# A change to a kernel

A Trainium2 kernel in Tile for eight cores. Each change is traced through the code before it is run; then its result is given, and at the end why.

## The inputs

From the reference program:

~~~python
kernel_name = 'mk_adj_preln_d4_adj_r2_9f3f6d'
~~~

The reference program's inputs, by name, type and shape, before any split over the cores:

~~~text
x: bfloat16 [8, 1024, 64]
adj: bfloat16 [1024, 1024]
L0_gnn_H: bfloat16 [1024, 64]
L0_gnn_W: bfloat16 [64, 64]
L0_gnn_W_ind: bfloat16 [64, 64]
L0_gnn_a_node: bfloat16 [64]
L0_gnn_a_gn: bfloat16 [64]
L0_gnn_a_ge: bfloat16 [64]
L0_gnn_fcW: bfloat16 [64, 128]
L0_gnn_fcb: bfloat16 [128]
L0_gnn_av: bfloat16 [128]
L1_gnn_W: bfloat16 [64, 64]
L1_gnn_a: bfloat16 [128]
L2_gnn_net_params: bfloat16 [8192]
L3_gnn_Wh: bfloat16 [8, 64, 128]
L3_gnn_bh: bfloat16 [8, 128]
L3_gnn_W_out: bfloat16 [1024, 64]
L3_gnn_b_out: bfloat16 [64]
~~~

## The kernel

This version passes the check below. Parts that the changes do not touch are left out, as marked.

~~~python
import ml_dtypes
import numpy as np
import concourse.bass as bass
import concourse.tile as tile
from concourse import mybir
from contextlib import ExitStack
F32 = mybir.dt.float32
BF = mybir.dt.bfloat16
I32 = mybir.dt.int32
I16 = mybir.dt.int16
ALU = mybir.AluOpType
ACT = mybir.ActivationFunctionType
# ... lines 13 to 17 left out
def bc(ap, n):
    return ap.unsqueeze(len(ap.shape)).broadcast_to(list(ap.shape) + [n])
def bmid(ap, n):
    return ap.unsqueeze(1).broadcast_to([ap.shape[0], n, ap.shape[1]])
def exact(tc, ins, c):
    nc = tc.nc
    V, S, G, T, D = nc.vector, nc.scalar, nc.gpsimd, nc.tensor, nc.sync
    xin, X, mine, adjT, idb, idf, wcat, fcb, fcbb = (c[k] for k in ("xin", "X", "mine", "adjT", "idb", "idf", "wcat", "fcb", "fcbb"))
    with ExitStack() as es:
# ... lines 27 to 30 left out
        def psA(shape, dt=F32):
            return pa.tile(shape, dt, name="xa", tag="a")
# ... lines 33 to 43 left out
        V.tensor_copy(out=X[:], in_=xin[:])
# ... lines 45 to 90 left out
        def attend(score, vals, o):
            for t in range(8):
# ... lines 93 to 102 left out
                pT = sb2([128, 8, 128], BF, "pT")
# ... lines 104 to 122 left out
        ps = mm2(wcat[:, 65:66].broadcast_to([64, 64]), hT, 64)
        lg = sb([64, 1024], F32, "lg")
        S.copy(out=lg[:], in_=ps[:])
        V.scalar_tensor_tensor(out=lg[:], in0=lg[:], scalar=0.2, in1=lg[:], op0=ALU.mult, op1=ALU.max)
        mb = sb([64, 1024], F32, "mb")
        V.tensor_tensor(out=lg[:], in0=lg[:], in1=c["mT"], op=ALU.mult)
        V.tensor_scalar(out=mb[:], in0=c["mT"], scalar1=1.0e9, scalar2=-1.0e9, op0=ALU.mult, op1=ALU.add)
        V.tensor_tensor(out=lg[:], in0=lg[:], in1=mb[:], op=ALU.add)
        mx = sb([64, 1], F32, "mx")
        V.reduce_max(out=mx[:], in_=lg[:], axis=AX.X)
        V.tensor_scalar(out=mx[:], in0=mx[:], scalar1=-1.0, scalar2=None, op0=ALU.mult)
        al = sb([64, 1024], BF, "al")
        De = sb([64, 1], F32, "De")
        S.activation(out=al[:], in_=lg[:], func=ACT.Exp, bias=mx[:], accum_out=De[:])
        V.reciprocal(out=De[:], in_=De[:])
        ps = psB([128, 8, 64], BF)
# ... lines 139 to 141 left out
        V.tensor_copy(out=aln[:], in_=ps[:])
        ps = psB([64, 64])
# ... lines 144 to 146 left out
        V.tensor_scalar(out=ha[:, 1, :], in0=ps[:], scalar1=De[:], scalar2=None, op0=ALU.mult)
        aggx = sb([64, 64], BF, "aggx")
        V.tensor_copy(out=aggx[:], in_=ha[:, 1, :])
        he = sb([64, 64], F32, "he")
        elu(ha[:, 0, :], ha[:, 1, :], he[:])
        ps = psB([64, 2, 64])
# ... lines 153 to 155 left out
        V.tensor_copy(out=haT[:], in_=ps[:])
        ps = psB([128, 64])
        T.matmul(ps[:], lhsT=c["fcW"][:], rhs=haT[:, 0, :], start=True, stop=True)
        th = sb([128, 64], BF, "th")
        S.activation(out=th[:], in_=ps[:], func=ACT.Tanh, bias=fcb[:, 0:1])
        ps = psB([64, 2])
# ... lines 162 to 164 left out
        V.tensor_copy(out=sg[:], in_=ps[:])
        ps = psB([128, 2, 64])
# ... lines 167 to 169 left out
        V.tensor_copy(out=sgb[:], in_=ps[:])
        cf = sb([128, 8, 64], F32, "cf")
        V.tensor_tensor(out=cf[:], in0=c["mk"], in1=bmid(sgb[:, 0, :], 8), op=ALU.mult)
        be = sb([128, 8, 64], F32, "be")
        V.tensor_scalar(out=be[:], in0=c["mk"], scalar1=1.0e9, scalar2=-1.0e9, op0=ALU.mult, op1=ALU.add)
        V.tensor_tensor(out=cf[:], in0=cf[:], in1=be[:], op=ALU.add)
        m8 = sb([128, 8], F32, "m8")
        V.reduce_max(out=m8[:], in_=cf[:], axis=AX.X)
        V.tensor_tensor(out=cf[:], in0=cf[:], in1=bc(m8[:], 64), op=ALU.subtract)
        S.activation(out=cf[:], in_=cf[:], func=ACT.Exp)
        V.reduce_sum(out=m8[:], in_=cf[:], axis=AX.X)
        V.reciprocal(out=m8[:], in_=m8[:])
        V.tensor_tensor(out=cf[:], in0=cf[:], in1=bc(m8[:], 64), op=ALU.mult)
        V.tensor_tensor(out=be[:], in0=bmid(sgb[:, 1, :], 8), in1=bc(gn[:], 64), op=ALU.add)
        S.activation(out=be[:], in_=be[:], func=ACT.Tanh, scale=0.5)
        V.tensor_scalar(out=be[:], in0=be[:], scalar1=0.5, scalar2=0.5, op0=ALU.mult, op1=ALU.add)
# ... lines 186 to 207 left out
        V.tensor_copy(out=pb16[:], in_=pair[:])
# ... lines 209 to 218 left out
        V.tensor_tensor(out=ci[:], in0=s2[:, 0, :], in1=s2[:, 1, :], op=ALU.subtract)
        S.activation(out=ci[:], in_=ci[:], func=ACT.Tanh, scale=0.5)
        V.tensor_scalar(out=ci[:], in0=ci[:], scalar1=0.5, scalar2=0.5, op0=ALU.mult, op1=ALU.add)
        V.tensor_tensor(out=X[:], in0=X[:], in1=pair[:, 1], op=ALU.add)
        df = sb([128, 8, 64], F32, "df")
        V.tensor_tensor(out=df[:], in0=pair[:, 0], in1=pair[:, 1], op=ALU.subtract)
        V.tensor_tensor(out=df[:], in0=df[:], in1=bc(ci[:], 64), op=ALU.mult)
        V.tensor_tensor(out=X[:], in0=X[:], in1=df[:], op=ALU.add)
# ... lines 227 to 234 left out
        ps = mm2(c["w1c"][:, 65:66].broadcast_to([64, 128]), hT)
        e2b = sb([128, 8, 128], F32, "e2b")
        S.copy(out=e2b[:].rearrange("p a b -> p (a b)"), in_=ps[:])
# ... lines 238 to 250 left out
        V.tensor_tensor(out=X[:], in0=X[:], in1=df[:], op=ALU.add)
# ... lines 252 to 268 left out
        V.tensor_copy(out=hT3[:], in_=transp(h)[:])
        h3 = sb([128, 8, 64], BF, "h3")
        V.tensor_copy(out=h3[:], in_=h[:])
# ... lines 272 to 291 left out
        h2 = sb([128, 8, 64], BF, "h2")
        ps = psB([128, 8, 64])
# ... lines 294 to 296 left out
        V.tensor_copy(out=h2[:], in_=ps[:])
        h2T = transp(h2)
        attend(scores(h2T, h2T), h2, o1)
        V.tensor_tensor(out=o1[:], in0=o1[:], in1=bmid(c["bof"][:], 8), op=ALU.add)
        V.scalar_tensor_tensor(out=o1[:], in0=o1[:], scalar=0.01, in1=o1[:], op0=ALU.mult, op1=ALU.max)
        V.tensor_tensor(out=mine[:], in0=X[:], in1=o1[:], op=ALU.add)
def kernel(tc, ins, outs):
    nc = tc.nc
    V, S, G, T, D = nc.vector, nc.scalar, nc.gpsimd, nc.tensor, nc.sync
    out = outs[0]
    with ExitStack() as es:
# ... lines 308 to 326 left out
        S.dma_start(out=con[:], in_=c1[:, :])
        idb = con[:, 0:128]
        trib = con[:, 128:256]
# ... lines 330 to 340 left out
        S.dma_start(out=wcat[:, 66:130], in_=ins["L0_gnn_W_ind"][:, :])
        S.dma_start(out=Hn[:], in_=ins["L0_gnn_H"].rearrange("(p t) e -> p t e", t=8))
# ... lines 343 to 347 left out
        G.dma_start(out=fcW[:], in_=ins["L0_gnn_fcW"][:, :])
        fcbb = cp.tile([128, 2], BF, name="fcbb")
        G.dma_start(out=fcbb[:, 0:1], in_=ins["L0_gnn_fcb"].rearrange("(p o) -> p o", o=1))
        G.dma_start(out=fcbb[:, 1:2], in_=ins["L0_gnn_av"].rearrange("(p o) -> p o", o=1))
# ... lines 352 to 363 left out
        for g2 in range(2):
# ... lines 365 to 371 left out
        for g2 in range(2):
            gr = slice(g2 * 64, g2 * 64 + 64)
# ... lines 374 to 385 left out
        G.tensor_copy(out=idf[:], in_=idb)
        nidb = cp.tile([128, 128], BF, name="nidb")
        G.tensor_scalar(out=nidb[:], in0=idb, scalar1=-1.0, scalar2=None, op0=ALU.mult)
        zrow = cp.tile([1, 512], BF, name="zrow")
        G.memset(zrow[:], 0.0)
        X = cp.tile([128, 8, 64], F32, name="X")
        adjn_v = adjn[:].rearrange("p t (m s) -> p t s m", s=8)
        adjT = cp.tile([128, 8, 1024], BF, name="adjT")
        def center(src, dt, st=None):
# ... lines 395 to 400 left out
            def half_c(hf):
                V.scalar_tensor_tensor(out=xc[:, hf], in0=src[:, hf], scalar=2.0, in1=bc(mn[:, hf], 64), op0=ALU.mult, op1=ALU.subtract)
# ... lines 403 to 405 left out
            half_c(slice(0, 4))
            V.tensor_tensor(out=dd[:], in0=dd[:], in1=dd[:], op=ALU.mult)
            V.tensor_scalar(out=vv[:], in0=vv[:], scalar1=4.0 / 64, scalar2=4e-5, op0=ALU.mult, op1=ALU.add)
            half_c(slice(4, 8))
            V.tensor_tensor(out=vv[:], in0=vv[:], in1=dd[:], op=ALU.add)
            def rstd(*fill):
                fill = list(fill)
                def gap():
                    if fill:
                        fill.pop(0)()
                gap()
                V.tensor_scalar(out=y[:].bitcast(I32), in0=vv[:].bitcast(I32), scalar1=-0.5, scalar2=float(0x5F3759DF), op0=ALU.mult, op1=ALU.add)
                for _ in range(2):
                    gap()
                    V.tensor_tensor(out=u[:], in0=y[:], in1=y[:], op=ALU.mult)
                    gap()
                    V.scalar_tensor_tensor(out=u[:], in0=u[:], scalar=-0.5, in1=vv[:], op0=ALU.mult, op1=ALU.mult)
                    gap()
                    V.scalar_tensor_tensor(out=y[:], in0=u[:], scalar=1.5, in1=y[:], op0=ALU.add, op1=ALU.mult)
                while fill:
                    gap()
            return xc, y, rstd
        def norm_bound(ps, col, name):
            T.matmul(ps[:], lhsT=col.broadcast_to([64, 128]), rhs=col, start=True, stop=True)
            b = cp.tile([128, 1], F32, name=name)
            def first():
                V.tensor_scalar(out=b[:], in0=ps[:], scalar1=66.0, scalar2=None, op0=ALU.mult)
                G.tensor_tensor(out=b[:], in0=b[:], in1=half[:], op=ALU.pow)
            return b, first, lambda: V.tensor_scalar(out=b[:], in0=b[:], scalar1=-1.0, scalar2=None, op0=ALU.mult)
        def transp(pool, src, hf, o, E, relu=True):
            ps = pool([64, 512], BF)
            for i in range(4):
                T.transpose(ps[:, i * 128 : (i + 1) * 128], src[:, hf * 4 + i, :], idb)
            sl = slice(hf * 512, hf * 512 + 512)
            if E is S:
                S.activation(out=o[:, sl], in_=ps[:], func=ACT.Relu if relu else ACT.Copy)
# ... lines 442 to 451 left out
        def psA(shape, dt=F32):
            return pa.tile(shape, dt, name="psa", tag="a")
# ... lines 454 to 461 left out
        def adjT_mm(tm):
            ps = (psT if tm % 2 == 0 else psB)([128, 8, 128], BF)
            for t in range(8):
                T.transpose(ps[:, t, :], adjn_v[:, t, tm, :], idb)
            return ps
        def adjT_ev(tm, ps):
            (S.copy if tm % 2 == 0 else V.tensor_copy)(out=adjT[:, tm, :].rearrange("p (t n) -> p t n", t=8), in_=ps[:])
# ... lines 469 to 474 left out
        G.tensor_copy(out=wcat[:, 0:64], in_=w0[:])
        def warm(n):
            ps = psG([128, 512])
            for i in range(n):
                T.matmul(ps[:], lhsT=onesb[:], rhs=onesb[:].unsqueeze(1).broadcast_to([128, 4, 128]), start=True, stop=True)
        psw = psQ([64, 64], BF)
        T.transpose(psw[:], w0[:], idb[:64, :64])
        hT = w2.tile([64, 1024], BF, name="hT0", tag="hT")
        xc, y, rstd = center(xin, BF)
        transp(psB, xc, 0, hT, S)
        w0T = cp.tile([64, 64], BF, name="w0T")
        V.tensor_copy(out=w0T[:], in_=psw[:])
        psw = psQ([64, 2])
        T.matmul(psw[:], lhsT=w0T[:], rhs=avec[:, 0:2], start=True, stop=True)
        V.tensor_copy(out=wcat[:, 64:66], in_=psw[:])
# ... lines 490 to 495 left out
        rstd(
# ... lines 497 to 510 left out
        tqs = [(slice(0, 3), 3), (slice(3, 6), 3), (slice(6, 8), 2)]
        pw_ = []
        for tt, n in tqs:
            ps = psB([128, 3, 130])
            for i in range(n):
                t = tt.start + i
                T.matmul(ps[:, i, :], lhsT=hT[:, t * 128 : (t + 1) * 128], rhs=wcat[:], start=True, stop=True)
            V.tensor_tensor(out=gs[:, tt, :], in0=ps[:, :n, 64:66], in1=bc(y[:, tt], 2), op=ALU.mult)
            pw_.append(ps)
        mT = cp.tile([128, 1024], BF, name="mT")
        psm = [psT([128, 512], BF), psQ([128, 512], BF)]
        for c in range(2):
            for t in range(4):
                T.transpose(psm[c][:, t * 128 : (t + 1) * 128], mk[:, c * 4 + t].rearrange("p a e -> p (a e)"), idb)
            S.copy(out=mT[:, c * 512 : (c + 1) * 512], in_=psm[c][:])
        warm(1)
        rk = cp.tile([128, 1024], BF, name="rk")
        psr = psA([128, 2, 512])
        for c in range(2):
            T.matmul(psr[:, c], lhsT=tri2[:].rearrange("p a b -> p (a b)"), rhs=mT[0:64, c * 512 : (c + 1) * 512], start=True, stop=True)
        warm(1)
        V.scalar_tensor_tensor(out=sn[:], in0=gs[:, :, 1], scalar=0.2, in1=gs[:, :, 1], op0=ALU.mult, op1=ALU.max)
        S.activation(out=hww[:, :, 64], in_=sn[:], func=ACT.Exp, bias=c0[:])
        for (tt, n), ps in zip(tqs, pw_):
            V.tensor_tensor(out=hW[:, tt], in0=ps[:, :n, 0:64], in1=bc(y[:, tt], 64), op=ALU.mult)
            S.copy(out=hwi[:, tt, 0:64], in_=ps[:, :n, 66:130])
        V.tensor_tensor(out=hww[:, :, 0:64], in0=hW[:], in1=hww[:, :, 64:65].broadcast_to([128, 8, 64]), op=ALU.mult)
        ps = psB([128, 65])
# ... lines 539 to 541 left out
        def rank(c):
            cs = slice(c * 512, (c + 1) * 512)
            V.scalar_tensor_tensor(out=rk[:, cs], in0=psr[:, c], scalar=1.0, in1=mT[:, cs], op0=ALU.add, op1=ALU.mult)
        def one_hot(i):
            V.tensor_scalar(out=oh[:, i, :], in0=rk[:], scalar1=kc5[:, i : i + 1], scalar2=None, op0=ALU.is_equal)
        warm(2)
        rank(0)
        D0 = wp.tile([128, 2], F32, name="D0")
        V.reciprocal(out=D0[:, 1:2], in_=ps[:, 64:65])
        ha = wp.tile([128, 2, 64], F32, name="ha")
        he = wp.tile([128, 64], F32, name="he")
        S.activation(out=he[:], in_=ps[:, 0:64], func=ACT.Exp, scale=D0[:, 1:2])
        S.activation(out=ha[:, 1, :], in_=ps[:, 0:64], func=ACT.Copy, scale=D0[:, 1:2])
        S.copy(out=D0[:, 0:1], in_=ps[:, 64:65])
        rank(1)
        V.tensor_scalar(out=he[:], in0=he[:], scalar1=1.0, scalar2=-1.0, op0=ALU.min, op1=ALU.add)
        V.tensor_tensor(out=ha[:, 0, :], in0=ha[:, 1, :], in1=he[:], op=ALU.max)
        for g2 in range(2):
            gr = slice(g2 * 64, g2 * 64 + 64)
            G.tensor_copy(out=aggx[gr, g2], in_=ha[gr, 1])
# ... lines 562 to 566 left out
        V.tensor_copy(out=haT[:], in_=psh[:])
# ... lines 568 to 573 left out
        def slot_mm(k, ths=(0, 1)):
            if 0 in ths:
                kps[k] = psA([128, 8, 2, 64])
            for th in ths:
                hs = slice(th * 4, th * 4 + 4)
                T.matmul(kps[k][:, hs], lhsT=nidb[:], rhs=hW[:, hs].unsqueeze(2).broadcast_to([128, 4, 2, 64]), start=True, stop=False)
                for t in range(th * 4, th * 4 + 4):
                    T.matmul(kps[k][:, t].rearrange("p k f -> p (k f)"), lhsT=oh[:, k, t * 128 : (t + 1) * 128], rhs=aggx[:].rearrange("p k f -> p (k f)"), start=False, stop=(t % 4 == 3))
        def slot_ev(k):
            dk[k] = w2.tile([128, 2, 64, 8], BF, name="dk", tag="kx")
            S.copy(out=dk[k][:].rearrange("p k f t -> p t k f"), in_=kps[k][:])
        def slot_mix(k):
            bk = bmb[:, 2 * k : 2 * k + 2, :].unsqueeze(2).broadcast_to([128, 2, 64, 8])
            z[k] = w2.tile([128, 2, 64, 8], BF, name="hz", tag="hpe")
            V.tensor_tensor(out=z[k][:], in0=dk[k][:], in1=bk, op=ALU.mult)
            V.tensor_tensor(out=z[k][:], in0=z[k][:], in1=hwb, op=ALU.add)
            ez[k] = w2.tile([128, 2, 64, 8], BF, name="hez", tag="hpT")
            S.activation(out=ez[k][:], in_=z[k][:], func=ACT.Exp)
        def slot_elu(k):
            V.tensor_scalar(out=ez[k][:], in0=ez[k][:], scalar1=1.0, scalar2=-1.0, op0=ALU.min, op1=ALU.add)
            V.tensor_tensor(out=ez[k][:], in0=ez[k][:], in1=z[k][:], op=ALU.max)
            ck = cfb[:, 2 * k : 2 * k + 2, :].unsqueeze(2).broadcast_to([128, 2, 64, 8])
            ec[k] = w2.tile([128, 2, 64, 8], BF, name="hec", tag="hec")
            (V if k == L - 1 else G).tensor_tensor(out=ec[k][:], in0=ez[k][:], in1=ck, op=ALU.mult)
        def slot_sum(k):
            for i in range(2):
                T.matmul(psg[:], lhsT=idb, rhs=ec[k][:, i].rearrange("p f t -> p (f t)"), start=(k + i == 0), stop=(k + i == L))
# ... lines 601 to 605 left out
        S.activation(out=th[:], in_=pst[:], func=ACT.Tanh, bias=fcb[:, 0:1])
        for tt, n in tqs:
            S.copy(out=hWf[:, :, tt].rearrange("p f t -> p t f"), in_=hW[:, tt])
        pss = psB([128, 2])
        grs = [slice(g2 * 64, g2 * 64 + 64) for g2 in range(2)]
        for gr in grs:
            T.matmul(pss[gr, 1:2], lhsT=haT[:, 1, :], rhs=avec[:, 2:3], start=True, stop=True)
        V.tensor_scalar(out=nmx[:], in0=psb[:], scalar1=-1.0, scalar2=None, op0=ALU.mult)
        one_hot(1)
        for gr in grs:
            T.matmul(pss[gr, 0:1], lhsT=th[:], rhs=fcbb[:, 1:2], start=True, stop=True)
        slot_mm(0, (0,))
        sx = wp.tile([128, 3], BF, name="sx")
        V.tensor_copy(out=sx[:, 1:2], in_=pss[:, 1:2])
        one_hot(2)
        V.tensor_tensor(out=sx[:, 2:3], in0=pss[:, 1:2], in1=sx[:, 1:2], op=ALU.subtract)
        S.activation(out=sx[:, 0:1], in_=pss[:, 0:1], func=ACT.Exp, bias=nmx[:])
# ... lines 623 to 625 left out
        for i in range(L):
            for g2, gr in enumerate(grs):
                for t in range(8):
                    T.matmul(psS[g2][:, t, i, :], lhsT=oh[gr, i, t * 128 : (t + 1) * 128], rhs=sx[gr, :], start=True, stop=True)
# ... lines 630 to 632 left out
        S.copy(out=scv[:, :, :, 1], in_=psS[1][:])
# ... lines 634 to 636 left out
        V.tensor_tensor(out=be[:], in0=sc[:, :, :, 1], in1=bc(gs[:, :, 0], K0), op=ALU.add)
# ... lines 638 to 646 left out
        V.tensor_tensor(out=cfb[:].rearrange("p k t -> p t k"), in0=sc[:, :, :, 0], in1=bc(m8r[:], K0), op=ALU.mult)
        G.tensor_tensor(out=hwi[:, :, 0:64], in0=hwi[:, :, 0:64], in1=bc(y[:], 64), op=ALU.mult)
        ok = cp.tile([128, 8], F32, name="ok")
        fm = cp.tile([128, 4], F32, name="fm")
        G.memset(ok[:], 1.0)
        G.memset(fm[:], 0.0)
# ... lines 653 to 655 left out
        lim = cp.tile([128, 2], F32, name="lim")
        G.memset(lim[:, 0:1], -float(K0))
        G.memset(lim[:, 1:2], -16.0)
# ... lines 659 to 662 left out
        junk = wp.tile([128, 1024], BF, name="junk")
        code = wp.tile([128, 1024], BF, name="code", tag="code")
        anyb = wp.tile([128, 1024], BF, name="anyb", tag="idp")
        rkk = wp.tile([128, 1024], BF, name="rkk", tag="rkk")
# ... lines 667 to 669 left out
        def squares(ts):
            for t in ts:
                S.activation(out=junk[:], in_=adjn[:, t, :], func=ACT.Square, accum_out=asq[:, t : t + 1])
        def negs(ts):
            for t in ts:
                G.tensor_scalar(out=negN[:, t, :], in0=adjn[:, t, :], scalar1=-NEG, scalar2=NEG, op0=ALU.mult, op1=ALU.add)
        def code_mm(jh, jis):
            if jis.start == 0:
                cops[jh] = (psQ, psT)[jh]([128, 4, 128])
            for ji in jis:
                for t in range(8):
                    T.matmul(cops[jh][:, ji, :], lhsT=adjn_v[:, t, jh * 4 + ji, :], rhs=idp[:, t, :], start=(t == 0), stop=(t == 7))
            if jis.stop == 4:
                S.copy(out=code[:, jh * 512 : (jh + 1) * 512], in_=cops[jh][:].rearrange("p a b -> p (a b)"))
        def gats(E, ss):
            for s in ss:
                E.tensor_scalar(out=gat[:, s, :], in0=rkk[:], scalar1=float(s + 1), scalar2=None, op0=ALU.is_equal)
        def adj_mul(rhs, ncol, evac, lt=adjT):
            pss = []
            for tq in range(2):
                ps = psB([128, 4, ncol])
                for i in range(4):
                    t = tq * 4 + i
                    for tm in range(8):
                        T.matmul(ps[:, i, :], lhsT=lt[:, tm, t * 128 : (t + 1) * 128], rhs=rhs[:, tm, :], start=(tm == 0), stop=(tm == 7))
                if evac is None:
                    pss.append(ps)
                else:
                    evac(ps, tq * 4, 4)
# ... lines 699 to 701 left out
        def ev0(ps, t0, nt):
            tt = slice(t0, t0 + nt)
            V.tensor_scalar(out=dg[:, tt], in0=ps[:, :, 64], scalar1=1.0, scalar2=None, op0=ALU.max)
# ... lines 705 to 710 stand in the diff
                psw1, psw2 = psQ([64, 2]), psB([64, 64], BF)
                T.matmul(psw1[:], lhsT=w1[:], rhs=a1[:], start=True, stop=True)
# ... lines 713 to 733 stand in the diff
            if k == 1:
                nT_first()
            if k == 2:
# ... lines 737 to 740 left out
                code_mm(0, range(0, 2))
            if k == 3:
                code_mm(0, range(2, 4))
                code_mm(1, range(0, 2))
        ips = adj_mul(hwi, 65, None)
        slot_elu(L - 1)
        slot_sum(L - 2)
        for tq in range(2):
            ev0(ips[tq], tq * 4, 4)
        slot_sum(L - 1)
        thp = wp.tile([128, 4, 1024], BF, name="thp", tag="k8")
        pgv = psg[:].rearrange("p (f t) -> p t f", t=8)
        V.tensor_copy(out=pair[:, 1, 0:4], in_=pgv[:, 0:4])
# ... lines 754 to 760 stand in the diff
        G.tensor_tensor(out=X[:], in0=xin[:], in1=pair[:, 1], op=ALU.add)
        Gbd = cp.tile([128, 8, 2, 64], BF, name="Gbd")
        Mp = wp.tile([128, 8, 2, 64], BF, name="Mp")
# ... lines 764 to 771 left out
        for i in range(2):
            for c in range(2):
                cs = slice(c * 512, (c + 1) * 512)
# ... lines 775 to 820 stand in the diff
        S.activation(out=Bj[:, 1, :], in_=ev[:, :, 1], func=ACT.Exp, scale=0.2, bias=nTs[:, 1:2])
        S.activation(out=Bj[:, 0, :], in_=ev[:, :, 1], func=ACT.Exp, scale=0.8, bias=nTs[:, 0:1])
# ... lines 823 to 838 stand in the diff
            S.activation(out=tg[:], in_=rkk[:], func=ACT.Abs, bias=gb[:, s : s + 1])
            S.activation(out=gat[:, s, :], in_=tg[:], func=ACT.Relu, scale=-1.0, bias=1.0)
        neg1 = cp.tile([128, 1], F32, name="neg1")
        G.memset(neg1[:], -1.0)
        S.activation(out=X[:], in_=X[:], func=ACT.Identity, bias=neg1[:])
        Pm = wp.tile([128, 8, 1024], BF, name="Pm", tag="p20")
        psP = [psB([128, 4, 65]) for _ in range(2)]
        for q in range(2):
# ... lines 847 to 854 stand in the diff
            for t in range(8):
                T.matmul(psP[t // 4][:, t % 4, :], lhsT=Pm[:, tm, t * 128 : (t + 1) * 128], rhs=whn[:, tm, :], start=False, stop=(tm == 2 and t % 4 == 3))
        wT = wp.tile([128, 8, 128], BF, name="wT")
        psw = psQ([128, 8, 128], BF)
        for hd in range(8):
            for g2 in range(2):
                T.transpose(psw[:, hd, g2 * 64 : (g2 + 1) * 64], wpad[0:64, 0, hd, :], idb[:64, :64])
        S.copy(out=wT[:], in_=psw[:])
        warm(4)
        gat_act(0)
        acc(3)
        warm(1)
# ... lines 867 to 870 left out
        for g2 in range(2):
            S.activation(out=Gbd[g2 * 64 : (g2 + 1) * 64, :, g2, :], in_=psw[g2 * 64 : (g2 + 1) * 64], func=ACT.Copy, scale=-1.0)
# ... lines 873 to 876 left out
        for g2 in range(2):
            S.activation(out=Mp[g2 * 64 : (g2 + 1) * 64, :, g2, :], in_=psw[g2 * 64 : (g2 + 1) * 64], func=ACT.Copy, scale=0.01 / 0.99)
        gat_act(1)
# ... lines 880 to 884 left out
        warm(14)
        gats(V, range(3, 4))
        o1 = wp.tile([128, 8, 64], F32, name="o1")
        ez1 = wp.tile([128, 8, 64], F32, name="ez1", tag="s2b")
        D1 = wp.tile([128, 8], F32, name="D1")
        dmn = wp.tile([128, 8], F32, name="dmn")
        st2 = w2.tile([128, 8, 6], F32, name="ln_st", tag="ln_st")
# ... lines 892 to 897 stand in the diff
            tt = slice(tq * 4, tq * 4 + 4)
            V.scalar_tensor_tensor(out=X[:, tt, :], in0=o1[:, tt, :], scalar=0.0, in1=X[:, tt, :], op0=ALU.max, op1=ALU.add)
        for tq in range(2):
            tt = slice(tq * 4, tq * 4 + 4)
            V.scalar_tensor_tensor(out=X[:, tt, :], in0=ez1[:, tt, :], scalar=1.0, in1=X[:, tt, :], op0=ALU.min, op1=ALU.add)
            for t in range(tq * 4, tq * 4 + 4):
                V.bn_stats(out=st2[:, t, :], in_=X[:, t, :])
        psw = psT([128, 8], BF)
        T.transpose(psw[:], bh8[:], idb[:8, :8])
        S.copy(out=bhf[:], in_=psw[:])
        S.copy(out=bhb[:], in_=psw[:])
        psw = psQ([128, 64])
        T.matmul(psw[:], lhsT=onesb[0:1, :], rhs=bo1[:], start=True, stop=True)
        S.copy(out=bof[:], in_=psw[:])
        gkv = gat[:].rearrange("m s (j g) -> m g (s j)", j=8)
        cdv = code[:].rearrange("m (j g) -> m g j", j=8)
        wjm = wp.tile([128, 128, 8], BF, name="wjm", tag="idp")
        wjs = {}
        def wj(n, ps=None, first=0):
            wjs["ps"] = psQ([128, 2, 32, 8]) if ps is None else ps
            for g2 in range(2):
                for gi in range(32):
                    g = g2 * 64 + first * 8 + gi
                    T.matmul(wjs["ps"][:, g2, gi, :], lhsT=gkv[:, g], rhs=cdv[:, g], start=True, stop=True)
        wjv = wjm[:].rearrange("k (a b) j -> k a b j", a=2)
        def wj_ev(E=None, first=0):
            o = wjv[:, :, first * 8 : first * 8 + 32]
            jb = jdiag.unsqueeze(1).unsqueeze(1).broadcast_to([128, 2, 32, 8])
            if E is V:
                V.tensor_tensor(out=o, in0=wjs["ps"][:], in1=jb, op=ALU.mult)
# ... lines 928 to 940 stand in the diff
            for i in range(4):
                t = tq * 4 + i
                T.matmul(ps[:, i, :], lhsT=zT[:, t * 128 : (t + 1) * 128], rhs=w2g[:, 0, :], start=True, stop=True)
            tt = slice(tq * 4, tq * 4 + 4)
            V.tensor_tensor(out=zw[:, tt], in0=ps[:], in1=bc(y[:, tt], 64), op=ALU.mult)
        warm(2)
        squares(range(0, 3))
        zn = w2.tile([128, 8, 64], BF, name="zn", tag="zw")
        gats(V, range(4, 10))
        G.memset(wo2[:], 0.0)
        G.tensor_copy(out=wo2[:, :, 1, :], in_=wo[:])
        Si = wp.tile([128, 8, 16, 8], BF, name="Si")
        G.tensor_copy(out=Si[:], in_=idb.rearrange("p (g i) -> p i g", i=8).unsqueeze(3).broadcast_to([128, 8, 16, 8]))
        pwr = cp.tile([128, 1], I16, name="pwr")
        G.tensor_copy(out=pwr[:], in_=con2[:, 2056:2057])
        def evz(ps, t0, nt):
            if t0 == 0:
                S.activation(out=zn[:, 0:4], in_=ps[:], func=ACT.Relu)
            else:
                V.tensor_scalar(out=zn[:, 4:8], in0=ps[:], scalar1=0.0, scalar2=None, op0=ALU.max)
        adj_mul(zw, 64, evz)
# ... lines 962 to 965 left out
        for tq in range(2):
            ps = psB([128, 4, 64])
            for i in range(4):
                t = tq * 4 + i
                T.matmul(ps[:, i, :], lhsT=zT[:, t * 128 : (t + 1) * 128], rhs=w2g[:, 1, :], start=True, stop=True)
            tt = slice(tq * 4, tq * 4 + 4)
            if tq == 0:
# ... lines 973 to 982 stand in the diff
        wj_ev()
        psw = psB([128, 1])
        for hd in range(8):
            for g2 in range(2):
                T.matmul(psw[:], lhsT=wo2[:, hd, g2 : g2 + 2].rearrange("p a c -> p (a c)"), rhs=bhb[:, hd : hd + 1], start=(hd == 0 and g2 == 0), stop=(hd == 7 and g2 == 1))
        S.activation(out=cbo[:], in_=psw[:], func=ACT.Copy, scale=0.01)
        xc, y, rstd = center(X, F32)
        rstd()
        h = w2.tile([128, 8, 64], BF, name="ln_h", tag="ln_h")
        for hf in (slice(0, 4), slice(4, 8)):
            V.scalar_tensor_tensor(out=h[:, hf], in0=xc[:, hf], scalar=0.0, in1=bc(y[:, hf], 64), op0=ALU.max, op1=ALU.mult)
# ... lines 994 to 996 left out
        Qbd = qq.rearrange("p (q g h t) -> p q g h t", q=64, g=2, h=8)
# ... lines 998 to 1002 left out
        pk = esB.enter_context(tc.psum_pool(name="pk", bufs=2))
        pS = esB.enter_context(tc.psum_pool(name="pS", bufs=2))
        pN = esB.enter_context(tc.psum_pool(name="pN", bufs=1))
        pT = esB.enter_context(tc.psum_pool(name="pT", bufs=1))
        pU = esB.enter_context(tc.psum_pool(name="pU", bufs=1))
        p2 = esB.enter_context(tc.psum_pool(name="p2", bufs=1))
# ... lines 1009 to 1011 left out
        for hf, pool, tag in ((0, pT, "t"), (1, p2, "h2")):
            ps = pool.tile([128, 4, 64], BF, name="psT", tag=tag)
            for t in range(4):
                for g2 in range(2):
                    gs_ = slice(g2 * 64, g2 * 64 + 64)
                    T.transpose(ps[gs_, t, :], h[gs_, hf * 4 + t, :], idb[gs_, gs_])
            if hf == 0:
                S.copy(out=hT[:, 0:4], in_=ps[:])
            else:
                V.tensor_copy(out=hT[:, 4:8], in_=ps[:])
        MB = wp.tile([128, 8, 128], BF, name="MB")
        kc = wp.tile([128, 128], BF, name="kc")
# ... lines 1024 to 1038 stand in the diff
                for i in range(4):
                    T.matmul(mps[c][:, i], lhsT=Si[:, c * 4 + i].rearrange("p g t -> p (g t)"), rhs=kc[:], start=True, stop=True)
                S.copy(out=kb[:, c * 4 : c * 4 + 4], in_=mps[c][:])
        def mask2():
            for c in range(2):
                cs = slice(c * 4, c * 4 + 4)
                V.tensor_tensor(out=kb[:, cs], in0=kb[:, cs], in1=pwr[:].unsqueeze(2).broadcast_to([128, 4, 128]), op=ALU.bitwise_and)
                V.tensor_scalar(out=MB[:, cs], in0=kb[:, cs], scalar1=0.0, scalar2=-NEG, op0=ALU.is_equal, op1=ALU.mult)
        def q_mm(pool, tag, qh, hp):
            ps = pool.tile([128, 2, 8, 32], F32, name="psq", tag=tag)
            for i in range(2):
                T.matmul(ps[:, i], lhsT=Gbd[:, 2 * hp + i].rearrange("p a c -> p (a c)"), rhs=hT[:, :, qh * 32 : qh * 32 + 32], start=True, stop=True)
# ... lines 1051 to 1065 stand in the diff
        gv = gat[:].rearrange("m s (j g q) -> m j g s q", j=8, g=2)
        rmx = cp.tile([128, 64], F32, name="rmx")
        ph2l = []
        h2T = cp.tile([64, 1024], BF, name="h2T")
        h2v = h2T[:].rearrange("c (t g q pp) -> c pp q g t", t=8, g=2, pp=2)
        def cat_in(v, hd, pool, tag):
            ps = pool.tile([128, 2, 2, 128], F32, name="psc", tag=tag)
# ... lines 1073 to 1076 left out
        def cat_relu(ps, hd, E):
            ct = w2.tile([128, 2, 2, 128], BF, name="ct", tag="ct")
            for i in range(2):
                if E is V:
                    V.tensor_scalar(out=ct[:, i], in0=ps[:, i], scalar1=bhf[:, hd + i : hd + i + 1], scalar2=0.0, op0=ALU.add, op1=ALU.max)
                else:
                    S.activation(out=ct[:, i], in_=ps[:, i], func=ACT.Relu, bias=bhf[:, hd + i : hd + i + 1])
            return ct
        def cat_out(v, hd, ct):
            if not ph2l:
                ph2l.append(p2.tile([128, 512], F32, name="ph2", tag="h2"))
# ... lines 1088 to 1092 left out
            if hd == 6:
                pv = po.rearrange("c (q g t) -> c q g t", q=8, g=2)
                S.activation(out=h2v[:, 0, v * 8 : v * 8 + 8], in_=pv[0:64], func=ACT.Identity, scale=0.99, bias=cbo[0:64])
                V.tensor_scalar(out=h2v[:, 1, v * 8 : v * 8 + 8], in0=pv[64:128], scalar1=0.99, scalar2=cbo[64:128], op0=ALU.mult, op1=ALU.add)
        kxs, kns, pes, pTl, kps = {}, {}, {}, {}, {}
        def gather(B, hf, out=True):
# ... lines 1099 to 1101 left out
            ps = pk.tile([128, 8, 16, 4], F32, name="psk", tag="k")
            for j in range(8):
                for g2 in range(2):
                    T.matmul(ps[g2 * 64 : (g2 + 1) * 64, j], lhsT=h[:, j, :], rhs=gv[:, j, g2, :, q0 : q0 + 4], start=True, stop=True)
# ... lines 1106 to 1108 left out
        def gather_out(B, hf):
            S.copy(out=kxs[B][:, hf * 4 : hf * 4 + 4].rearrange("p q (s j) -> p q s j", j=8), in_=kps[B, hf][:].rearrange("p j s q -> p q s j"))
        def score(B, hf):
            ps = pS.tile([128, 4, 128], F32, name="pss", tag="s")
            T.matmul(ps[:], lhsT=sel[:, B], rhs=MB[:, hf * 4 : hf * 4 + 4, :], start=True, stop=False)
            for ii in range(4):
                i = hf * 4 + ii
                T.matmul(ps[:, ii, :], lhsT=Qbd[:, B * 8 + i].rearrange("p g h t -> p (g h t)"), rhs=kxs[B][:, i, :], start=False, stop=(ii == 3))
            V.tensor_reduce(out=rmx[:, B * 8 + hf * 4 : B * 8 + hf * 4 + 4], in_=ps[:], axis=AX.X, op=ALU.min)
            return ps
        def expo(B, hf, ps):
# ... lines 1120 to 1122 left out
            for ii in range(4):
                i = hf * 4 + ii
                S.activation(out=pes[B][:, i], in_=ps[:, ii], func=ACT.Exp, scale=-1.0, bias=rmx[:, B * 8 + i : B * 8 + i + 1], accum_out=Dhs[B][:, 0, i : i + 1])
        def normal(B, hf):
            hs = slice(hf * 4, hf * 4 + 4)
            V.reciprocal(out=Dhs[B][:, 1, hs], in_=Dhs[B][:, 0, hs])
            G.tensor_tensor(out=pes[B][:, hs], in0=pes[B][:, hs], in1=bc(Dhs[B][:, 1, hs], 128), op=ALU.mult)
        def flip(B, hf):
            if hf == 0:
                psTs[B] = pT.tile([128, 8, 128], BF, name="pst", tag="t")
            for i in range(hf * 4, hf * 4 + 4):
                T.transpose(psTs[B][:, i, :], pes[B][:, i, :], idb)
        def attend(B):
            psu = pU.tile([128, 4, 2, 64], F32, name="psu", tag="u")
            for i in range(8):
                for g2 in range(2):
                    T.matmul(psu[(i % 2) * 64 : (i % 2) * 64 + 64, i // 2, g2, :], lhsT=kns[B][:, i, g2, :], rhs=pTl[B][:, i, g2 * 64 : (g2 + 1) * 64], start=True, stop=True)
            V.tensor_copy(out=UT[:, B * 4 : B * 4 + 4].rearrange("p q g h t -> p (q g h t)"), in_=psu[:].rearrange("p q g r -> p (q g r)"))
        Dhs, psTs = {}, {}
# ... lines 1142 to 1156 stand in the diff
                if B > 0:
                    normal(B - 1, 1)
                if late:
                    cat_out(*late)
                    late = None
                if B >= 3:
                    ct = cat_relu(cat_in(v, c0, pk, "k"), c0, S)
                if B < 7:
                    gather(B + 1, 0, False)
                if B < 8:
                    pss.append(score(B, 1))
                if B > 0:
                    flip(B - 1, 0)
                if B < 8:
                    psn = pN.tile([128, 8, 128], BF, name="psn", tag="n")
                    for i in range(8):
                        T.transpose(psn[:, i, :], kxs[B][:, i, :], idb)
# ... lines 1174 to 1185 left out
                if B >= 3:
                    cat_out(v, c0, ct)
                    late = (v, c0 + 2, cat_relu(cat_in(v, c0 + 2, pk, "k"), c0 + 2, V))
# ... lines 1189 to 1208 stand in the diff
            ct2 = cat_relu(cps[1], 2, S)
            cat_out(3, 0, ct)
            cps.append(cat_in(3, 6, pS, "s"))
            cat_out(3, 2, ct2)
            ct = cat_relu(cps[2], 4, V)
# ... lines 1214 to 1219 stand in the diff
        pS = esD.enter_context(tc.psum_pool(name="pS2", bufs=2))
        pT = esD.enter_context(tc.psum_pool(name="pT2", bufs=2))
        pU = esD.enter_context(tc.psum_pool(name="pU2", bufs=2))
        h2 = cp.tile([128, 8, 65], BF, name="h2")
        G.memset(h2[:, :, 64:65], 1.0)
        ps = pU.tile([128, 8, 64], BF, name="psh", tag="u")
        for t in range(8):
            T.transpose(ps[:, t, :], h2T[:, t * 128 : (t + 1) * 128], idb[:64, :64])
        V.tensor_tensor(out=h2[:, :, 0:64], in0=ps[:], in1=bmid(bof[:], 8), op=ALU.add)
# ... lines 1229 to 1232 left out
        for t in range(8):
            ps = pS.tile([128, 8, 128], F32, name="pso2", tag="s")
# ... lines 1235 to 1237 left out
            V.tensor_tensor_reduce(out=sm, in0=ps[:], in1=negv[:, t], scale=1.0, scalar=-3.0e38, op0=ALU.add, op1=ALU.max, accum_out=mxo[:, 0, t : t + 1])
            neg = V.tensor_scalar(out=mxo[:, 1, t : t + 1], in0=mxo[:, 0, t : t + 1], scalar1=-1.0, scalar2=None, op0=ALU.mult)
            pe = w2.tile([128, 8, 128], BF, name="ope", tag="hpe")
            S.activation(out=pe[:], in_=sm, func=ACT.Exp, bias=mxo[:, 1, t : t + 1])
            psT_ = pT.tile([128, 8, 128], BF, name="pst2", tag="t")
            for tm in range(8):
                T.transpose(psT_[:, tm, :], pe[:, tm, :], idb)
            pTs = w2.tile([128, 8, 128], BF, name="opT", tag="hpT")
            if t in (1, 3, 6):
                S.copy(out=pTs[:], in_=psT_[:])
            else:
                V.tensor_copy(out=pTs[:], in_=psT_[:])
            if t % 4 == 0:
                pso = pU.tile([128, 4, 65], F32, name="puo", tag="u")
            for tm in range(8):
                T.matmul(pso[:, t % 4, :], lhsT=pTs[:, tm, :], rhs=h2[:, tm, :], start=(tm == 0), stop=(tm == 7))
            if t % 4 == 3:
                tt = slice(t - 3, t + 1)
# ... lines 1256 to 1258 left out
                V.tensor_tensor(out=o3[:], in0=pso[:, :, 0:64], in1=bc(rc[:], 64), op=ALU.mult)
                V.scalar_tensor_tensor(out=o3[:], in0=o3[:], scalar=0.01, in1=o3[:], op0=ALU.mult, op1=ALU.max)
                V.tensor_tensor(out=mine[:, tt, :], in0=X[:, tt, :], in1=o3[:], op=ALU.add)
            if t == 5:
                with tc.issue_after(neg.ins):
                    V.tensor_tensor(out=dmn[:], in0=asq[:], in1=dsum[:], op=ALU.is_equal)
                    V.tensor_reduce(out=ok[:, 0:1], in_=dmn[:], axis=AX.X, op=ALU.min)
                    V.tensor_scalar(out=ok[:, 1:3], in0=fm[:, 0:2], scalar1=0.0, scalar2=None, op0=ALU.is_equal)
                    G.tensor_scalar(out=ok[:, 3:4], in0=D0[:, 0:1], scalar1=1.0e-25, scalar2=None, op0=ALU.is_ge)
                    V.tensor_tensor(out=dmn[:], in0=m8[:], in1=D1[:], op=ALU.min)
                    V.tensor_reduce(out=fm[:, 3:4], in_=dmn[:], axis=AX.X, op=ALU.min)
                    G.tensor_scalar(out=ok[:, 4:5], in0=fm[:, 3:4], scalar1=1.0e-25, scalar2=None, op0=ALU.is_ge)
# ... lines 1271 to 1274 left out
            if t == 7:
                V.tensor_reduce(out=gx[:, 1:2], in_=mxo[:, 0, :], axis=AX.X, op=ALU.min)
                V.tensor_scalar(out=ok[:, 6:7], in0=gx[:, 1:2], scalar1=20.0, scalar2=None, op0=ALU.is_ge)
                psf = pU.tile([1, 8], F32, name="psf", tag="u")
# ... lines 1279 to 1286 left out
        with tc.If(flag != 0, preferred_fallthrough_block=False):
            exact(tc, ins, dict(xin=xin, X=X, mine=mine, adjT=adjT, idb=idb, idf=idf, wcat=wcat, avec=avec, fcW=fcW, fcbb=fcbb, fcb=fcb, mk=mk[:, :, 0, :], mT=mT[0:64], w1c=w1c, w2g=w2g, w3=wpad[0:64, 0], wo=wo, Gt=Gbd[0:64, :, 0], bhf=bhf, bof=bof))
# ... lines 1289 to 1294 left out
~~~

## The check

Each version is built for the chip and then run in the instruction-level simulator with its race detector on. The run must end, and the outputs must be finite and agree with the reference within bounds. A version can fail by a data race, a semaphore race, a deadlock, NaN or inf, wrong values, a read of memory that it has not written, or a refusal by the build. The simulator fills memory that was never written with NaN and refuses most reads of bytes that still belong to an earlier tile. Tile gives a tile its slot at its first write; tiles of one tag take their slots in the order in which the code first writes them, while other ready work may be reordered; a deadlock over slots is found when the kernel is built.

## Change 1, to the kernel above

~~~diff
--- before.py
+++ after.py
@@ -705,6 +705,7 @@
             V.reciprocal(out=dg[:, tt], in_=dg[:, tt])
             V.tensor_tensor(out=pair[:, 0, tt, :], in0=ps[:, :, 0:64], in1=bc(dg[:, tt], 64), op=ALU.mult)
             V.tensor_copy(out=dsum[:, tt], in_=ps[:, :, 64])
+        negs(range(0, 3))
         w1c = cp.tile([64, 66], BF, name="w1c")
         for k in range(L):
             if k == 0:
@@ -713,21 +714,27 @@
                 T.transpose(psw2[:], w1[:], idb[:64, :64])
             if k == 1:
                 nT, nT_first, nT_neg = norm_bound(psQ([128, 1]), w1c[:, 65:66], "nT")
+            if k == 0:
+                slot_mix(0)
             if k + 1 < L:
                 slot_ev(k + 1)
                 tps = [tps0 if k == 0 else adjT_mm(2 * k), adjT_mm(2 * k + 1)]
             if k + 2 < L:
                 slot_mm(k + 2)
-            slot_mix(k)
             if k > 0:
-                slot_elu(k - 1)
+                slot_mix(k)
+            if k != 1:
+                slot_elu(max(k - 1, 0))
             if k > 1:
                 slot_sum(k - 2)
             if k + 1 < L:
                 adjT_ev(2 * k, tps[0])
-                adjT_ev(2 * k + 1, tps[1])
-            if k == 0:
-                negs(range(0, 3))
+                if k == 0:
+                    tps1 = tps[1]
+                else:
+                    adjT_ev(2 * k + 1, tps[1])
+            if k == 1:
+                adjT_ev(1, tps1)
             if k == 0:
                 V.tensor_copy(out=w1c[:, 64:66], in_=psw1[:])
                 V.tensor_copy(out=w1c[:, 0:64], in_=psw2[:])
@@ -754,7 +761,6 @@
         S.copy(out=pair[:, 1, 4:8], in_=pgv[:, 4:8])
         pTs_ = [w2.tile([64, 1024], BF, name=f"pT{i}", tag="hT") for i in range(2)]
         transp(psQ, pair[:, 0], 0, pTs_[0], S, False)
-        code_mm(1, range(2, 4))
         transp(psB, pair[:, 0], 1, pTs_[0], V, False)
         transp(psB, pair[:, 1], 0, pTs_[1], S, False)
         transp(psQ, pair[:, 1], 1, pTs_[1], V, False)
@@ -775,46 +781,48 @@
                 ps = psB([128, 512])
                 T.matmul(ps[:], lhsT=fcW[:], rhs=pTs_[i][:, cs], start=True, stop=True)
                 S.activation(out=thp[:, i, cs], in_=ps[:], func=ACT.Tanh, bias=fcb[:, 0:1])
-        V.tensor_scalar(out=anyb[:], in0=code[:], scalar1=1.0, scalar2=None, op0=ALU.min)
+            if i == 0:
+                code_mm(1, range(2, 4))
         df = wp.tile([128, 8, 64], F32, name="df", tag="s2b")
         V.tensor_tensor(out=df[:], in0=pair[:, 0], in1=pair[:, 1], op=ALU.subtract)
         V.tensor_scalar(out=df[:], in0=df[:], scalar1=0.5, scalar2=None, op0=ALU.mult)
         V.tensor_tensor(out=X[:], in0=X[:], in1=df[:], op=ALU.add)
-        psr = psA([128, 2, 512])
-        for c in range(2):
-            T.matmul(psr[:, c], lhsT=trib, rhs=anyb[:, c * 512 : (c + 1) * 512], start=True, stop=True)
+        V.tensor_scalar(out=anyb[:], in0=code[:], scalar1=1.0, scalar2=None, op0=ALU.min)
         ps = psT([128, 8])
         for t in range(8):
             for i in range(2):
                 T.matmul(ps[:, t : t + 1], lhsT=thp[:, i, t * 128 : (t + 1) * 128], rhs=fcbb[:, 1:2] if i == 0 else aab[:, 1:2], start=(i == 0), stop=(i == 1))
-        warm(7)
         ci = wp.tile([128, 8], F32, name="ci")
         S.activation(out=ci[:], in_=ps[:], func=ACT.Tanh, scale=0.5)
+        psr = psA([128, 2, 512])
         for c in range(2):
             cs = slice(c * 512, (c + 1) * 512)
-            V.scalar_tensor_tensor(out=rkk[:, cs], in0=psr[:, c], scalar=1.0, in1=anyb[:, cs], op0=ALU.add, op1=ALU.mult)
+            T.matmul(psr[:, c], lhsT=trib, rhs=anyb[:, cs], start=True, stop=False)
+            T.matmul(psr[:, c], lhsT=idb, rhs=anyb[:, cs], start=False, stop=True)
+        warm(5)
         hf = slice(5, 8)
         G.tensor_tensor(out=df[:, hf], in0=df[:, hf], in1=bc(ci[:, hf], 64), op=ALU.mult)
         G.tensor_tensor(out=X[:, hf], in0=X[:, hf], in1=df[:, hf], op=ALU.add)
         hf = slice(0, 5)
         V.tensor_tensor(out=df[:, hf], in0=df[:, hf], in1=bc(ci[:, hf], 64), op=ALU.mult)
         V.tensor_tensor(out=X[:, hf], in0=X[:, hf], in1=df[:, hf], op=ALU.add)
+        S.copy(out=rkk[:], in_=psr[:].rearrange("p a b -> p (a b)"))
         xc, y, rstd = center(X, BF)
-        negs(range(3, 8))
+        G.tensor_tensor(out=rkk[:], in0=rkk[:], in1=anyb[:], op=ALU.mult)
+        negs(range(3, 5))
         hT = w2.tile([64, 1024], BF, name="hT1", tag="hT")
         transp(psB, xc, 0, hT, S)
         transp(psB, xc, 1, hT, S)
         rstd()
         whn = cp.tile([128, 8, 65], BF, name="whn")
         ev = cp.tile([128, 8, 2], F32, name="ev")
-        pws = []
         for tq in range(2):
             ps = psB([128, 4, 66])
             for i in range(4):
                 t = tq * 4 + i
                 T.matmul(ps[:, i, :], lhsT=hT[:, t * 128 : (t + 1) * 128], rhs=w1c[:], start=True, stop=True)
             V.tensor_tensor(out=ev[:, tq * 4 : tq * 4 + 4, :], in0=ps[:, :, 64:66], in1=bc(y[:, tq * 4 : tq * 4 + 4], 2), op=ALU.mult)
-            pws.append(ps)
+            S.copy(out=whn[:, tq * 4 : tq * 4 + 4, 0:64], in_=ps[:, :, 0:64])
         Rn = cp.tile([128, 8], BF, name="Rn")
         S.activation(out=Rn[:], in_=ev[:, :, 0], func=ACT.Exp, scale=-0.8, bias=nTs[:, 0:1])
         Bj = wp.tile([128, 2, 8], F32, name="Bj")
@@ -823,16 +831,14 @@
         yB = wp.tile([128, 8], F32, name="yB")
         V.tensor_tensor(out=yB[:], in0=y[:], in1=Bj[:, 1, :], op=ALU.mult)
         S.copy(out=whn[:, :, 64], in_=Bj[:, 1, :])
-        def whn_mul(tq):
-            tt = slice(tq * 4, tq * 4 + 4)
-            V.tensor_tensor(out=whn[:, tt, 0:64], in0=pws[tq][:, :, 0:64], in1=bc(yB[:, tt], 64), op=ALU.mult)
+        G.tensor_tensor(out=whn[:, :, 0:64], in0=whn[:, :, 0:64], in1=bc(yB[:], 64), op=ALU.mult)
         Ar = wp.tile([128, 8, 512], BF, name="Ar", tag="k8")[:, 0:2]
         for hf in range(2):
             ps = psT([128, 512]) if hf == 0 else psQ([128, 512])
             for t in range(4):
                 T.matmul(ps[:, t * 128 : (t + 1) * 128], lhsT=Rn[:, hf * 4 + t : hf * 4 + t + 1].broadcast_to([128, 128]), rhs=idb, start=True, stop=True)
             if hf == 0:
-                whn_mul(0)
+                gats(V, range(2, 3))
             (S.copy if hf == 0 else V.tensor_copy)(out=Ar[:, hf], in_=ps[:])
         tg = wp.tile([128, 1024], BF, name="tg", tag="tg")
         def gat_act(s):
@@ -847,8 +853,6 @@
             T.matmul(psP[q][:].rearrange("p a b -> p (a b)"), lhsT=onesb[0:1, :], rhs=zrow[:, 0:260], start=True, stop=False)
         for tm in range(8):
             V.tensor_scalar(out=Pm[:, tm, :], in0=Ar.rearrange("p a b -> p (a b)"), scalar1=Bj[:, 0, tm : tm + 1], scalar2=None, op0=ALU.max)
-            if tm == 2:
-                whn_mul(1)
             E = G if tm in (0, 1, 2) else V
             E.tensor_tensor(out=Pm[:, tm, :], in0=Pm[:, tm, :], in1=adjT[:, tm, :], op=ALU.mult)
         def acc(tm):
@@ -892,6 +896,8 @@
         for tq in range(2):
             tt = slice(tq * 4, tq * 4 + 4)
             V.reciprocal(out=dg[:, tt], in_=psP[tq][:, :, 64])
+        for tq in range(2):
+            tt = slice(tq * 4, tq * 4 + 4)
             V.tensor_tensor(out=o1[:, tt, :], in0=psP[tq][:, :, 0:64], in1=bc(dg[:, tt], 64), op=ALU.mult)
             S.activation(out=ez1[:, tt, :], in_=o1[:, tt, :], func=ACT.Exp)
         for tq in range(2):
@@ -928,13 +934,12 @@
             else:
                 S.copy(out=o, in_=wjs["ps"][:])
                 G.tensor_tensor(out=o, in0=o, in1=jb, op=ALU.mult)
-        gat_act(2)
         xc, y, rstd = center(X, BF, st2)
         zT = w2.tile([64, 1024], BF, name="hT2", tag="hT")
         transp(psB, xc, 0, zT, S)
         transp(psB, xc, 1, zT, S)
         warm(2)
-        rstd()
+        rstd(lambda: gats(V, range(15, 16)))
         zw = w2.tile([128, 8, 64], BF, name="zw", tag="zw")
         for tq in range(2):
             ps = psB([128, 4, 64])
@@ -973,10 +978,12 @@
                 S.copy(out=zw[:, tt], in_=ps[:])
             else:
                 V.tensor_copy(out=zw[:, tt], in_=ps[:])
-        gats(V, range(10, 16))
-        squares(range(3, 7))
+        gats(V, range(10, 13))
+        squares(range(3, 6))
         def ev2(ps, t0, nt):
             V.scalar_tensor_tensor(out=X[:, t0 : t0 + nt, :], in0=ps[:], scalar=0.0, in1=X[:, t0 : t0 + nt, :], op0=ALU.max, op1=ALU.add)
+            if t0 == 0:
+                gats(V, range(13, 15))
         adj_mul(zw, 64, ev2)
         V.reciprocal(out=D1[:], in_=dg[:])
         wj(64)
@@ -1024,15 +1031,18 @@
         G.memset(kc[:], 0.0)
         kb = wp.tile([128, 8, 128], I16, name="kb", tag="tg")
         mps = {}
-        def mask0(pool, tag, first):
-            ps = pool.tile([128, 128], F32, name="psc", tag=tag)
+        def mask0(pool, tag, first, ev=True):
+            ps = mps["c"] = pool.tile([128, 128], F32, name="psc", tag=tag)
             for g2 in range(2):
                 gr = slice(g2 * 64 + first * 8, g2 * 64 + first * 8 + 32)
                 for j in range(8):
                     T.matmul(ps[gr], lhsT=wjm[:, gr, j], rhs=idb, start=(j == 0), stop=(j == 7))
+            if ev:
+                mask0_ev(first)
+        def mask0_ev(first=0):
             for g2 in range(2):
                 gr = slice(g2 * 64 + first * 8, g2 * 64 + first * 8 + 32)
-                S.copy(out=kc[gr], in_=ps[gr])
+                S.copy(out=kc[gr], in_=mps["c"][gr])
         def mask1():
             for c in range(2):
                 mps[c] = pk.tile([128, 4, 128], F32, name="psm", tag="k")
@@ -1051,15 +1061,18 @@
             return ps
         def q_ev(ps, qh, hp):
             qs, hs = slice(qh * 32, qh * 32 + 32), slice(2 * hp, 2 * hp + 2)
-            S.copy(out=Qbd[0:64, qs, 0, hs, :], in_=ps[0:64].rearrange("p h t q -> p q h t"))
-            V.tensor_copy(out=Qbd[64:128, qs, 1, hs, :], in_=ps[64:128].rearrange("p h t q -> p q h t"))
-        qps = [q_mm(*a, 0, hp) for hp, a in enumerate([(pS, "s"), (pS, "s"), (pU, "u"), (pN, "n")])]
+            for g2 in (hp % 2, 1 - hp % 2):
+                (S.copy if g2 == 0 else V.tensor_copy)(out=Qbd[g2 * 64 : g2 * 64 + 64, qs, g2, hs, :], in_=ps[g2 * 64 : g2 * 64 + 64].rearrange("p h t q -> p q h t"))
+        qpl = [(pS, "s"), (pS, "s"), (pU, "u"), (pN, "n")]
+        qps = [q_mm(*qpl[0], 0, 0)]
+        mask0(p2, "h2", 0, False)
+        qps += [q_mm(*qpl[hp], 0, hp) for hp in range(1, 4)]
         q_ev(qps[0], 0, 0)
-        mask0(p2, "h2", 0)
-        for hp in range(1, 4):
-            q_ev(qps[hp], 0, hp)
-            if hp == 2:
-                mask1()
+        mask0_ev()
+        q_ev(qps[1], 0, 1)
+        mask1()
+        q_ev(qps[2], 0, 2)
+        q_ev(qps[3], 0, 3)
         mask2()
         order.close()
         UT = wp.tile([128, 32, 2, 8, 8], BF, name="UT", tag="k8")
@@ -1142,15 +1155,15 @@
         with tc.manual_schedule(engines={ET.PE, ET.DVE, ET.Activation}):
             gather(0, 0)
             gather(0, 1)
+            wjp = p2.tile([128, 2, 32, 8], F32, name="pwj", tag="h2")
+            wj(64, wjp, 4)
             late = None
             for B in range(9):
                 v, c0 = (B - 3) // 2, 0 if B % 2 else 4
                 if B < 8:
                     pss = [score(B, 0)]
                 if B == 0:
-                    qps = [q_mm(*a, 1, hp) for hp, a in enumerate([(pT, "t"), (pU, "u"), (p2, "h2")])]
-                if B == 1:
-                    wj_ev(V, 4)
+                    qps = [q_mm(*a, 1, hp) for hp, a in enumerate([(pT, "t"), (pU, "u")])]
                 if B == 2:
                     mask1()
                     mask2()
@@ -1189,20 +1202,16 @@
                 if B > 0:
                     attend(B - 1)
                 if B == 0:
-                    q_ev(qps[2], 1, 2)
+                    q_ev(q_mm(pk, "k", 1, 2), 1, 2)
                     q_ev(q_mm(pk, "k", 1, 3), 1, 3)
-                    wj(64, p2.tile([128, 2, 32, 8], F32, name="pwj", tag="h2"), 4)
+                    wj_ev(V, 4)
                 if B < 8:
                     expo(B, 1, pss[1])
                 if B == 0:
                     q_ev(qps[0], 1, 0)
                     q_ev(qps[1], 1, 1)
-                    squares(range(7, 8))
                 if B == 1:
                     mask0(p2, "h2", 4)
-                if B in (0, 8):
-                    r = (rk, rkk)[B // 8]
-                    S.activation(out=junk[:], in_=r[:], func=ACT.Relu, bias=lim[:, B // 8 : B // 8 + 1], accum_out=fm[:, B // 8 : B // 8 + 1])
             cat_out(*late)
             cps = [cat_in(3, 0, pS, "s"), cat_in(3, 2, pS, "s"), cat_in(3, 4, pk, "k")]
             ct = cat_relu(cps[0], 0, V)
@@ -1214,6 +1223,9 @@
             ct2 = cat_relu(cps[3], 6, S)
             cat_out(3, 4, ct)
             cat_out(3, 6, ct2)
+        squares(range(6, 8))
+        for i, r in enumerate((rk, rkk)):
+            S.activation(out=junk[:], in_=r[:], func=ACT.Relu, bias=lim[:, i : i + 1], accum_out=fm[:, i : i + 1])
         gx = cp.tile([128, 2], F32, name="gx")
         esB.close()
         esD = ExitStack()
~~~

### Trace

1. The hunks in order.
   - `negs(range(0, 3))` moves ahead of the `k` loop (negN, GpSimd).
   - The slot loop is reordered: `slot_mix(0)` and `slot_elu(0)` come earlier, and `adjT_ev(1)` is delayed to k=1 (tags kx, hpe, hpT, hec; psB).
   - `code_mm(1, range(2, 4))` moves into the tanh loop (psT tile `cops[1]`).
   - `anyb` moves later. `rkk` becomes two accumulating matmuls, a ScalarE copy and a GpSimd product (psA).
   - `negs(range(3, 8))` becomes `negs(range(3, 5))`.
   - `whn` goes through a ScalarE copy and GpSimd; `pws` and `whn_mul` are dropped.
   - `gat_act(2)` becomes `gats(V, range(2, 3))`, and the gats and squares ranges are re-cut.
   - The `dg` reciprocals are split from the products.
   - `mask0` is split, `q_ev` alternates halves, and q_mm/wj tiles change pools (p2 "h2", pk "k").
   - The last squares and the two `fm` accumulations move after the manual schedule.

2. Slot loop. Does each slot still get mix, elu and sum once, in order? k=0 gives mix 0, ev 1, elu 0. k=1 gives mix 1 and no elu. k=2 gives mix 2, elu 1, sum 0. The last trip gives mix L-1, elu L-2, sum L-3, and after the loop come elu L-1, sum L-2 and sum L-1. Every index occurs once and each producer precedes its reader. `dk[0]` comes from an unprinted line, as it did before. Closed.

3. Delayed `adjT_ev(1, tps1)`. Does `adjT_mm(3)` need the psB slot that tps1 holds? At k=1, `tps = [... adjT_mm(2*k), adjT_mm(2*k+1)]` writes a second odd psB tile while tps1 is still unread. The pool depth is not printed. The three `pw_` tiles of psB are all written before the loop that reads them for hW. The delayed evacuation reads only tps1 itself, though VectorE's copy of the `adjT_mm(3)` tile is written ahead of it. No cycle is shown. All eight `tm` rows are still evacuated.

4. Moved `code_mm(1, range(2, 4))`. `cops[1]` is a psT tile opened at k=3 and now held through the transposes, which use psQ and psB, and through the i=0 tanh matmuls, which use psB. Lines 764 to 771 are left out and could use psT; nothing printed shows a conflict. `jis.stop == 4` still evacuates `code` before `anyb` reads it, and the next printed psT request, `psT([128, 8])`, follows that. Closed on printed lines.

5. Rank arithmetic. Before, it was `(psr + 1) * anyb`. Now psr = trib·anyb + idb·anyb, which is then multiplied by anyb. With anyb in {0, 1} the results are the same. Each `psr[:, c]` is 512 fp32, one bank, and its start matmul is followed by its own stop matmul, so no second `start` clears an open group; the Trainium skill's page on PSUM sets the zero region as that bank over the written quadrants. The GpSimd product reads only SBUF (`rkk`, `anyb`). Closed.

6. `whn`. The PSUM source is read by ScalarE, and GpSimd then multiplies SBUF by `bc(yB[:], 64)`. Columns 0:64 are all written by the two `tq` copies and column 64 by `S.copy(out=whn[:, :, 64]...)`. It costs one extra bf16 rounding. Legal.

7. `gat` coverage. `gat_act(0)` and `gat_act(1)` remain. `gats` gives 2, 3, 4–9, 10–12, 13–14 in `ev2` at t0=0, and 15 as the filler of `rstd`. The filler is popped by the first `gap()`. All 16 planes are written before `wj` and `gather`. Closed.

8. `squares` coverage: 0–2, 3–5, then 6–7 after the manual block. `asq` is read at t=5 in `V.tensor_tensor(out=dmn[:], in0=asq[:], ...)`, later in program order. `fm[:, 0:2]` is likewise written before its compare. Whether `adjn` shares its slot with a later tile is not printed.

9. `negs` coverage. Is every row of negN still written? `negs(ts)` writes `negN[:, t, :]` only for t in ts. Before: 0–2 and 3–7, eight rows. After: `negs(range(0, 3))` and `negs(range(3, 5))`, rows 0–4. No added line in any hunk writes rows 5, 6 or 7, and the moved blocks contain no other negN write. The old pair covered the eight rows exactly, so an unprinted call would have been a duplicate.

10. Are rows 5–7 read? The output attention runs `for t in range(8)` with `V.tensor_tensor_reduce(out=sm, in0=ps[:], in1=negv[:, t], ...)`. `negv` is defined in a left-out line; its name and its role as the additive mask tie it to `negN`, whose values are 0 where the adjacency is 1 and NEG where it is 0. At t=0 to 4 the rows exist. At t=5, VectorE reads 1024 bf16 values per partition that nothing wrote. There is no wait to miss, since no producer exists. Those bytes are either the NaN fill or what an earlier tile left in that slot. A NaN would then pass through `sm`, the Exp and the product into `mine[:, tt, :]` for t 4–7.

11. p2 "h2" order. `mask0(p2, "h2", 0, False)` is read by `mask0_ev()` before `wjp` is written. `wj_ev(V, 4)` at B=0 reads `wjs["ps"]`, which is wjp, and fills `wjv[:, :, 32:64]`. `mask0(p2, "h2", 4)` at B=1 then reads rows 32–63 and 96–127. `mps["c"]` does not clash with keys 0 and 1. Closed.

12. pk "k" at B=0. `q_ev(q_mm(pk, "k", 1, 2), 1, 2)` evacuates before the next `q_mm(pk, "k", 1, 3)`, so the second can reuse the first's slot. The pair ordering in `q_ev` touches 0:64 with ScalarE and 64:128 with VectorE, which are different quadrants. Closed, with lines 1174 to 1185 unseen.

13. Weighing. The slot and PSUM rearrangements close on the printed lines. The shrunken `negs` range leaves rows 5–7 of the mask without a writer, on every schedule, and the loop at t=5 reads them. The first symptom is the unwritten read itself; NaN in the output would be its consequence. The forecast is a read of memory that was never written, or that still holds another tile's bytes, with NaN as the nearest alternative label.

Verdict before the run: it reads memory that it has not written, or goes out of bounds (chance of passing: 5 in 100).

### Result

The version read memory that it had not written, or went out of bounds.

~~~text
concourse.bass_interp.WorkerFailure: Worker process crashed during simulation: 1 (exit code 1), 2 (exit code 1), 3 (exit code 1), 4 (exit code 1), 5 (exit code 1), 6 (exit code 1), 7 (exit code 1), 8 (exit code 1)
Worker 1 raised RuntimeError: Attempt to read data for sbuf tensor negN_516 (id: 82) accessed memory that's uninitialized
(The other workers' errors are in this exception's `raised`, and on stderr.)
~~~

## Trying a fix

Steps 9 and 10 found this fault. The message names `negN_516` on worker 1, uninitialized: rows 5 to 7, cut off when `negs(range(3, 8))` became `negs(range(3, 5))`. A repair has to write those three rows; restoring the range at that line gives each row exactly one writer.

~~~diff
--- before.py
+++ after.py
@@ -810,5 +810,5 @@
         xc, y, rstd = center(X, BF)
         G.tensor_tensor(out=rkk[:], in0=rkk[:], in1=anyb[:], op=ALU.mult)
-        negs(range(3, 5))
+        negs(range(3, 8))
         hT = w2.tile([64, 1024], BF, name="hT1", tag="hT")
         transp(psB, xc, 0, hT, S)
~~~

With rows 3 to 7 written after rows 0 to 2, all eight rows of `negN` have a writer before the output attention reads them. The call stood at this place in the passing version, so it needs no new space. The remaining risk lies in what the first fault hid, above all the comparison of the outputs: the late `squares` reading `adjn` and writing `junk` after the manual block, the swapped PSUM tiles, or the held `tps1` could still show there. The build already finished, so slot deadlocks are unlikely. Chance of passing: 85 in 100.

The patched version passed the check.

The run confirms that the missing rows were the fault and that the change's other rearrangements pass together; no run tested them singly, and the patched version was not run on a chip. The message names no row; 5 to 7 come from the code. The patch cures the fault. It gives up the shortened GpSimd `negs` call. A separate later call for those rows, ahead of the output attention, would also do.

## Why change 1 failed

The deciding rule comes from the check: most reads of bytes never written are refused, and so is this one of `negv[:, t]` by `tensor_tensor_reduce`. Before the change, two calls of `negs` together covered all eight rows.

A chip could be harmed too (not run): nothing in the printed code writes those rows, so `tensor_tensor_reduce` would take leftover bytes as the adjacency mask, and the attention for t = 5, 6 and 7 could be wrong unless the `exact` path under `flag` replaced it.

The trace in hindsight. The forecast was right, and by the real cause. Step 9 decided it and step 10 found the reader.

Two statements are false. Step 1 says that the wj tile changes pools; it is a `p2` tile of tag "h2" before and after, and is written and read earlier. Step 10 says a NaN would pass "into `mine[:, tt, :]` for t 4–7"; the missing rows are 5, 6 and 7, and `pso[:, t % 4, :]` keeps each t in its own columns, so row 4 stays sound.

Step 3 (psB depth), step 4 (lines between the transposes and the tanh loop), step 8 (the slot of `adjn`) and step 12 rested on left-out lines. Step 13 overstates this when it says that the slot and PSUM rearrangements "close on the printed lines": step 3 left the depth of psB open, and steps 4 and 12 left lines unseen. The patched version keeps all of those rearrangements, so their doubts are settled for the check, not for a chip.

To carry over. When a change re-cuts the ranges of a helper that fills a tile row by row, add up the rows over all its calls and compare the union with the range of the loop that reads the tile.
